# A change to a kernel

A Trainium2 kernel in Tile. Each change is traced through the code before it is run; then its result is given, and at the end why.

## The inputs

From the reference program:

~~~python
kernel_name = 'mk_seq_postln_d1_jaxref_r8_f17f9a'
_drawn_inputs = setup_inputs
def setup_inputs(seed: int=0):
    np.random.seed(seed)
    _w = jnp.asarray
    def _L0_attn_setup():
        import jax, jax.numpy as jnp
        import numpy as np
        H, KV, HD, HID = (32, 8, 128, 512)
        THETA, FACTOR, HI_FF, LO_FF, ORIG_MAX = (500000.0, 8.0, 4.0, 1.0, 1024)
        def _llama3_inv_freq():
            inv = 1.0 / THETA ** (np.arange(0, HD, 2, dtype=np.float64) / HD)
            wavelen = 2.0 * np.pi / inv
            low_wl = ORIG_MAX / LO_FF
            high_wl = ORIG_MAX / HI_FF
            smooth = (ORIG_MAX / wavelen - LO_FF) / (HI_FF - LO_FF)
            scaled = np.where(wavelen > low_wl, inv / FACTOR, inv)
            mid = (wavelen <= low_wl) & (wavelen >= high_wl)
            scaled = np.where(mid, (1 - smooth) * inv / FACTOR + smooth * inv, scaled)
            return scaled.astype(np.float32)
        def _rope_cos_sin(T):
            inv = _llama3_inv_freq()
            pos = np.arange(T, dtype=np.float32)
            freqs = pos[:, None] * inv[None, :]
            emb = np.concatenate([freqs, freqs], axis=-1)
            return (jnp.asarray(np.cos(emb)), jnp.asarray(np.sin(emb)))
        def _rotate_half(x):
            x1, x2 = jnp.split(x, 2, axis=-1)
            return jnp.concatenate([-x2, x1], axis=-1)
        key = jax.random.key(seed)
        ks = jax.random.split(key, 5)
        s = 1.0 / np.sqrt(HID)
        return {'x': jax.random.normal(ks[0], (1, 256, HID), jnp.float32), 'wq': jax.random.normal(ks[1], (HID, H * HD), jnp.float32) * s, 'wk': jax.random.normal(ks[2], (HID, KV * HD), jnp.float32) * s, 'wv': jax.random.normal(ks[3], (HID, KV * HD), jnp.float32) * s, 'wo': jax.random.normal(ks[4], (H * HD, HID), jnp.float32) * s}
    _L0_attn_in = _L0_attn_setup()
    def _L0_ffn_setup():
        import jax, jax.numpy as jnp
        import numpy as np
        RMS_EPS = 1e-05
        key = jax.random.key(seed)
        k1, k2, k3, k4 = jax.random.split(key, 4)
        B, S, H, I = (1, 256, 512, 1792)
        x = jax.random.normal(k1, (B, S, H), dtype=jnp.float32)
        ln_w = jnp.ones((H,), dtype=jnp.float32)
        gate_w = jax.random.normal(k2, (I, H), dtype=jnp.float32) * 0.02
        up_w = jax.random.normal(k3, (I, H), dtype=jnp.float32) * 0.02
        down_w = jax.random.normal(k4, (H, I), dtype=jnp.float32) * 0.02
        return {'x': x, 'ln_w': ln_w, 'gate_w': gate_w, 'up_w': up_w, 'down_w': down_w}
    _L0_ffn_in = _L0_ffn_setup()
    _d = {'L0_attn_x': _L0_attn_in['x'], 'L0_attn_wq': _L0_attn_in['wq'], 'L0_attn_wk': _L0_attn_in['wk'], 'L0_attn_wv': _L0_attn_in['wv'], 'L0_attn_wo': _L0_attn_in['wo'], 'L0_ffn_ln_w': _L0_ffn_in['ln_w'], 'L0_ffn_gate_w': _L0_ffn_in['gate_w'], 'L0_ffn_up_w': _L0_ffn_in['up_w'], 'L0_ffn_down_w': _L0_ffn_in['down_w']}
    _x0 = _d['L0_attn_x']
    _d['L0_attn_x'] = jax.random.normal(jax.random.fold_in(jax.random.key(seed), 1), (1, 1024, 512), dtype=_x0.dtype)
    del _x0
    return _d
def setup_inputs(seed=0):
    import zlib
    import numpy as np
    out = dict(_drawn_inputs(seed))
    spreads = {'L0_ffn_ln_w': (1.0, 0.2)}
    factors = {}
    for name, (base, spread) in spreads.items():
        noise = np.random.default_rng([zlib.crc32(name.encode()), seed]).standard_normal(out[name].shape)
        drawn = base * np.exp(spread * noise) if base else spread * noise
        out[name] = jnp.asarray(drawn.astype(out[name].dtype))
    for name, factor in factors.items():
        out[name] = (out[name] * factor).astype(out[name].dtype)
    return out
~~~

## The kernel

This version passes the check below. Parts that the changes do not touch are left out, as marked.

~~~python
import math
from collections import deque
from contextlib import ExitStack
import concourse.bass as bass
import concourse.tile as tile
from concourse import mybir
from concourse._compat import with_exitstack
from concourse.masks import make_identity
F32 = mybir.dt.float32
BF16 = mybir.dt.bfloat16
AF = mybir.ActivationFunctionType
ALU = mybir.AluOpType
AX = mybir.AxisListType
PSUM = bass.MemoryType.PSUM
P = 128
T = 1024
HID = 512
OH = HID // 2
HEADS = 32
KV = 8
HD = 128
REP = HEADS // KV
INNER = 1792
NT = T // P
NC = HID // P
NI = INNER // P
W = 512
Q = 32
B = P // Q
EPS = 1e-5
MASKED = 3.0e38
ORDER = [7, 1, 5, 3, 4, 2, 6, 0]
REGION = 10
TURNED = 8
ISSUED = 12
LANDED = 3
NORMED = 4
STATISTICS = 1
FACTORS = 3
TURN = 0.5
COPY = 5
PAIR = 7
HEAVY = 33 + 36 + NT // 2 * PAIR
HELD = 1
KEPT = PAIR
PLAIN = [0, 1, KV * REP // 2 - 1]
BY = {0: 12, KV - 1: 3}
MOST = 2.5
STEP = 3.5
LAG = 7
EARLIER = 0
LEAST = 2
# ... lines 53 to 69 left out
):
    nc = tc.nc
    scale = 1.0 / math.sqrt(HD)
    def pool(name, bufs, **kw):
        return ctx.enter_context(tc.tile_pool(name=name, bufs=bufs, **kw))
    const = pool("const", 1)
    small = pool("small", 6)
    wide = pool("wide", 1)
    qp = pool("qp", 1)
    wp = pool("wp", 12)
    cp = pool("cp", 9)
    ps_s = pool("ps_s", 2, space=PSUM)
    ps_m = pool("ps_m", 4, space=PSUM)
    def matmul(*args, **kw):
        tc.keep_in_program_order(nc.tensor.matmul(*args, **kw))
    def turn(dst, src):
        tc.keep_in_program_order(nc.tensor.transpose(dst, src, ident))
    def pair(name):
        return ps_s.tile([P, 2 * W], F32, tag="pair", name=name)
    def mbank(name):
        return ps_m.tile([P, W], F32, tag="mbank", name=name)
    def stat(tag, name):
        return small.tile([P, 1], F32, tag=tag, name=name)
    def rows(name):
        return wp.tile([P, W], F32, tag="w", name=name)
    def piece(name):
        return cp.tile([P, T], F32, tag="c", name=name)
    x_in, sums, res = x, [], [None] * NT
    for k in range(NT // 2):
        t = const.tile([P, 7, OH], F32, tag=f"sums{k}", name=f"sums{k}")
# ... lines 100 to 103 left out
    ident = const.tile([P, P], F32, tag="ident", name="ident")
    make_identity(nc, ident)
    eps = const.tile([P, 2], F32, tag="eps", name="eps")
    nc.gpsimd.memset(eps[:, 0:1], EPS)
    nc.gpsimd.memset(eps[:, 1:2], EPS * EPS)
    lnw = const.tile([P, NC], F32, tag="lnw", name="lnw")
    mvs = const.tile([P, NT, 2], F32, tag="mvs", name="mvs")
    rs = const.tile([P, 2, NT], F32, tag="rs", name="rs")
    def statistics(i, mv, name):
        parts = small.tile([P, 6], F32, tag="bn", name=f"{name}_bn{i}")
        nc.vector.bn_stats(parts, res[i])
        nc.vector.bn_aggr(mv, parts)
    with ExitStack() as att:
        ap = att.enter_context(tc.tile_pool(name="ap", bufs=2))
        xy = att.enter_context(tc.tile_pool(name="xy", bufs=1))
        mask = xy.tile([P, T], BF16, tag="mask", name="mask")
# ... lines 120 to 130 left out
        blocks = wide.tile([P, 7, NC // 2, W], F32, tag="wide", name="blocks")
# ... lines 132 to 134 left out
        xs, ys = (
            xy.tile([P, REGION * B * P], F32, tag=n, name=n) for n in ("turned", "moved")
        )
        wvs, wks, wqs, wos, sums_of = {}, {}, {}, {}, {}
        def load_wv(g):
            if g == KV:
                return
            t = rows(f"wv{g}").rearrange("p (c f) -> p c f", c=NC)
            src = wv[:, g * HD : (g + 1) * HD]
            nc.sync.dma_start(t, src.rearrange("(c p) f -> p c f", p=P))
            wvs[g] = t
        def load_wk(g):
            if g == KV:
                return
            t = ap.tile([P, NC, HD], F32, tag="wk", bufs=1, name=f"wk{g}")
            src = wk[:, g * HD : (g + 1) * HD]
            nc.sync.dma_start(t, src.rearrange("(c p) f -> p c f", p=P))
            nc.gpsimd.tensor_scalar(t, t, -scale, 1.0, ALU.mult, ALU.mult)
            wks[g] = t
        def load_wq(n):
            if n >= HEADS:
                return
            t = rows(f"wq{n}").rearrange("p (c f) -> p c f", c=NC)
            src = wq[:, n * HD : (n + 1) * HD]
            nc.sync.dma_start(t, src.rearrange("(c p) f -> p c f", p=P))
            wqs[n] = t
        def weigh(n):
            if 2 * n >= HEADS or n in PLAIN:
                return
            a, b = wqs[2 * n], wqs[2 * n + 1]
            b11, b21, b12, b22 = a[:, :2], a[:, 2:], b[:, :2], b[:, 2:]
            t = ap.tile([P, 3, NC // 2, HD], F32, tag="uq", bufs=1, name=f"uq{n}")
            u1, u2, u4, u3 = t[:, 0], t[:, 1], t[:, 2], b12
            nc.gpsimd.tensor_tensor(u1, b12, b11, ALU.subtract)
            nc.gpsimd.tensor_tensor(u3, b22, b12, ALU.subtract)
            nc.gpsimd.tensor_tensor(u2, b22, u1, ALU.subtract)
            nc.gpsimd.tensor_tensor(u4, b21, u2, ALU.subtract)
            sums_of[n] = b11, b21, b22, u1, u2, u3, u4
        def difference(w):
            nc.gpsimd.tensor_tensor(w[:, 2:], w[:, 2:], w[:, :2], ALU.subtract)
        def operands(w, even):
            x1, x2 = (s1, a22) if even else (a11, a12)
            return [(w[:, c], (x1 if c < 2 else x2)[:, c % 2]) for c in range(NC)]
        def load_wo(g):
            blocks = {}
            for r in range(2):
                for c in range(2):
                    t = rows(f"wo{g}_{r}{c}").rearrange("p (h f) -> p h f", h=2)
                    h0 = (g * REP + 2 * r) * HD
                    src = wo[h0 : h0 + 2 * HD, c * OH : (c + 1) * OH]
                    nc.sync.dma_start(t, src.rearrange("(h p) f -> p h f", p=P))
                    blocks[r, c] = t
            wos[g] = [blocks[k] for k in ((0, 0), (0, 1), (1, 0), (1, 1))]
            if 0 < g < KV - 1:
                weigh_wo(g)
        def weigh_wo(g):
            b11, b12, b21, b22 = wos[g]
            u1, u2, u4 = (
                rows(f"{n}_{g}").rearrange("p (h f) -> p h f", h=2)
                for n in ("u1", "u2", "u4")
            )
            u3 = b12
            nc.gpsimd.tensor_tensor(u1, b12, b11, ALU.subtract)
            nc.gpsimd.tensor_tensor(u3, b22, b12, ALU.subtract)
            nc.gpsimd.tensor_tensor(u2, b22, u1, ALU.subtract)
            nc.gpsimd.tensor_tensor(u4, b21, u2, ALU.subtract)
            wos[g] = (b11, b21, b22), (u1, u2, u3, u4)
        def load_x(k):
            for n in range(2):
                i = ORDER[2 * k + n]
                to = sums[k][:, 2:4, :] if n else sums[k][:, 1:7:5, :]
                src = x_in[i * P : (i + 1) * P, :]
                nc.sync.dma_start(to, src.rearrange("p (n f) -> p n f", n=2))
        def begin_sums(k):
            a1, _, _, a5, a6, a7, a3 = (sums[k][:, n, :] for n in range(7))
            nc.gpsimd.memset(a1, 0.0)
            nc.gpsimd.memset(sums[k][:, 4:6, :], 0.0)
            nc.gpsimd.tensor_tensor(a3, a3, a5, ALU.subtract)
        def load_block(queue_of, block, half, c):
            queue_of.dma_start(
                block[:, c % 2], x_t[c * P : (c + 1) * P, half * W : (half + 1) * W]
            )
# ... lines 217 to 238 left out
        kTs, vs = {}, {}
        held_q = qp.tile([P, 3, T // 2 // Q, REP, Q], F32, tag="q", name="queries")
        def queries(g, even):
            return held_q[:, (2 * g + even) % 3]
        nc.vector.tensor_tensor(s1, a21, a22, ALU.add)
        current = added = None
        def values(g, even):
            if g not in vs:
                vs[g] = piece(f"v{g}").rearrange("p (j f) -> p j f", j=NT)
            pv = mbank(f"v_ps{g}_{even}")
            for j in range(NT // 2):
                for c, (w, x) in enumerate(operands(wvs[g], even)):
                    matmul(
                        pv[:, j * HD : (j + 1) * HD],
                        lhsT=x[:, j * P : (j + 1) * P],
                        rhs=w,
                        start=(c == 0),
                        stop=(c == NC - 1),
                    )
                if j == NT // 2 - 1:
                    nc.scalar.copy(
                        vs[g][:, 1 - even :: 2, :], pv.rearrange("p (j f) -> p j f", f=HD)
                    )
                    if even:
                        load_wv(g + 1)
                    else:
                        with tc.issue_after(added.ins):
                            difference(wvs[g])
                yield NC * HD / W
        def alike(t, dst):
            return t.rearrange("p (n q) -> p n q", q=dst.shape[-1])
        def rotate(dst, src, even, name):
            nonlocal added
            ts = slice(even * W, (even + 1) * W)
            b = ap.tile([P, W], F32, tag="rope_b", name=f"{name}_b{even}")
            def swapped():
                for to, of in ((slice(0, 64), slice(64, P)), (slice(64, P), slice(0, 64))):
                    nc.vector.tensor_tensor(
                        alike(b, dst)[to], src[of], alike(sin[:, ts], dst)[of], ALU.mult
                    )
            nc.vector.tensor_tensor(dst, src, alike(cos[:, ts], dst), ALU.mult)
            swapped()
            added = nc.gpsimd.tensor_tensor(dst, dst, alike(b, dst), ALU.add)
        chores = deque(), deque()
        def rotate_later(dst, even, name):
            ts = slice(even * W, (even + 1) * W)
            b = []
            def half(to, of):
                if not b:
                    b.append(ap.tile([P, W], F32, tag="rope_b", name=f"{name}_b{even}"))
                nc.vector.tensor_tensor(
                    alike(b[0], dst)[to], dst[of], alike(sin[:, ts], dst)[of], ALU.mult
                )
            def whole():
                nc.vector.tensor_tensor(dst, dst, alike(cos[:, ts], dst), ALU.mult)
                nc.gpsimd.tensor_tensor(dst, dst, alike(b[0], dst), ALU.add)
            low, high = slice(0, 64), slice(64, P)
            chores[even].extend([lambda: half(low, high), lambda: half(high, low), whole])
        def chore(behind=None):
            nonlocal current
            if current is None:
                current = next((c for c in chores if c), None)
            if current is None:
                return False
            with tc.issue_after(behind) if behind is not None else ExitStack():
                current.popleft()()
            if len(current) % 3 == 0:
                current = None
            return True
        def project(dst, w, even, name, diff=True):
            ps = mbank(f"{name}_ps{even}")
            for c, (w_c, x_c) in enumerate(operands(w, even)):
                matmul(ps, lhsT=w_c, rhs=x_c, start=(c == 0), stop=(c == NC - 1))
                if c < NC - 1:
                    yield 1
            rotate(dst, alike(ps, dst), even, name)
            if not even and diff:
                difference(w)
            yield 1
        def project_keys(g, even):
            if g not in kTs:
                kTs[g] = piece(f"kT{g}")
            dst = kTs[g].rearrange("p (n q) -> p n q", q=P)[:, 1 - even :: 2, :]
            yield from project(dst, wks[g], even, f"k{g}")
            if even and g > 0:
                load_wk(g + 1)
        def project_queries(g, head, even):
            dst = queries(g, even)[:, :, head, :]
            yield from project(dst, wqs[g * REP + head], even, f"q{g}_{head}", g > 0)
            if even and head % 2:
                for h in (head - 1, head):
                    load_wq((g + 1) * REP + h)
                weigh((g * REP + head) // 2 + 1)
        def project_two(g, n):
            b11, b21, b22, u1, u2, u3, u4 = sums_of[g * 2 + n]
            u = f"{g}_{n}"
            v = ap.tile([P, W], F32, tag="v", bufs=1, name=f"qv{u}")
            c11, c12, c21, c22 = (
                queries(g, even)[:, :, 2 * n + h, :] for even in range(2) for h in range(2)
            )
            v_q = alike(v, c11)
            ps = {}
            products = (
                (1, b11, a11), (2, b21, a12), (6, u2, s2), (5, u1, s1), (3, b22, s4),
                (7, u3, s3), (4, u4, a22),
            )
            for k, w, x in products:
                ps[k] = mbank(f"q{u}_p{k}")
                q = alike(ps[k], c11)
                for c in range(NC // 2):
                    matmul(
                        ps[k], lhsT=w[:, c], rhs=x[:, c], start=c == 0, stop=c == NC // 2 - 1
                    )
                    if c < NC // 2 - 1:
                        yield 1
                if k == 1:
                    nc.scalar.copy(v, ps[1])
                elif k == 2:
                    nc.vector.tensor_tensor(c11, q, v_q, ALU.add)
                    rotate_later(c11, 0, f"q{u}_0")
                elif k == 6:
                    nc.vector.tensor_tensor(v, ps[6], v, ALU.add)
                elif k == 5:
                    nc.vector.tensor_tensor(c12, q, v_q, ALU.add)
                elif k == 7:
                    nc.vector.tensor_tensor(v, ps[7], v, ALU.add)
                    nc.vector.tensor_tensor(c22, alike(ps[5], c22), v_q, ALU.add)
                    rotate_later(c22, 1, f"q{u}_1")
                elif k == 4:
                    nc.vector.tensor_tensor(c21, q, v_q, ALU.add)
                    rotate_later(c21, 1, f"q{u}_0")
                    for h in range(2):
                        load_wq((g + 1) * REP + 2 * n + h)
                    weigh(g * 2 + n + 1)
                else:
                    nc.vector.tensor_tensor(c12, q, c12, ALU.add)
                    rotate_later(c12, 0, f"q{u}_1")
                yield 1
        def projections(g):
            some = NT // 2 * NC * HD / W
            pieces = [(NC, project_keys(g, even)) for even in range(2)]
            pieces.append((some, values(g, 0)))
            for n in range(REP // 2):
                if g * 2 + n in PLAIN:
                    pieces += [(NC, project_queries(g, 2 * n + h, 0)) for h in range(2)]
                else:
                    pieces.append((PAIR * 2, project_two(g, n)))
            pieces.append((some, values(g, 1)))
            return pieces
        last_of_all = cleared = None
        def scores(g, t, kT, x):
            nonlocal last_of_all, cleared
            n, i, b = (t + 1) * Q, t // B, t % B
            full = (i + 1) * P
            u = f"{g}_{t}"
            s = pair(f"s{u}")
            for k0 in range(0, n, W):
                k1 = min(n, k0 + W)
                matmul(
                    s[:, k0:k1],
                    lhsT=queries(g, i % 2 == 0)[:, i // 2 * B + b].rearrange("p h q -> p (h q)"),
                    rhs=kT[:, k0:k1],
                    start=True,
                    stop=True,
                )
            low = stat("low", f"low{u}")
            extreme = nc.vector.tensor_tensor_reduce(
                out=s[:, :n],
                in0=s[:, :n],
                in1=mask[:, T - n :],
                scale=1.0,
                scalar=MASKED,
                op0=ALU.add,
                op1=ALU.min,
                accum_out=low,
            )
            for _ in range(2 if i == 0 else 1):
                chore(extreme.ins)
            p = piece(f"p{u}")
            if n < full:
                cleared = nc.gpsimd.memset(p[:, n:full], 0.0)
            total = stat("total", f"total{u}")
            nc.scalar.activation(
                p[:, :n], s[:, :n], AF.Exp, bias=low, scale=-1.0, accum_out=total
            )
            share = stat("share", f"share{u}")
            nc.vector.reciprocal(share, total)
            last_of_all = nc.scalar.activation(p[:, :n], p[:, :n], AF.Copy, scale=share)
            if x is None:
                return p[:, :full]
            nc.vector.transpose(
                x[:, :, :, b, :].rearrange("p b j q -> p j b q"),
                p[:, :full].rearrange("p (j b k) -> p j b k", b=B, k=Q),
            )
        def place(g, p, i):
            if g == KV - 1 and p in (0, 4):
                return f"spare{p}", 0, NT
            return ("moved", 0, i + 1) if p % 2 == 0 else ("moved", REGION - i - 1, REGION)
        def overlap(a, b):
            return a[0] == b[0] and a[1] < b[2] and b[1] < a[2]
        def part(region, p, i):
            n = (i + 1) * B * P
            return region[:, :n] if p % 2 == 0 else region[:, REGION * B * P - n :]
        spare = []
        def turned(g, p, i):
            if g == KV - 1 and p == NT - 1:
                return None
            if g == KV - 1 and p in (2, 4):
                x = spare[0][:, NT * B * P :][:, : (i + 1) * B * P]
            else:
                x = part(xs, p, i)
            return x.rearrange("p (b j t q) -> p b j t q", b=B, t=B, q=Q)
        def gather(g, p, i, x):
            if x is None:
                return part(ys, p, i)
            if g == KV - 1 and p == 0:
                spare.append(wide.tile([P, 7 * NC // 2 * W], F32, tag="wide", name="spare"))
# ... lines 456 to 472 left out
        whole = [False] * NT
# ... lines 474 to 476 left out
        def pin(ins):
            if draining:
                tc.keep_in_program_order(ins)
        def statistics(i):
            k = ORDER.index(i)
            parts = small.tile([P, 6], F32, tag="bn", name=f"ln1_bn{i}")
            pin(nc.vector.bn_stats(parts, res[i]))
            pin(nc.vector.bn_aggr(mvs[:, k, :], parts))
        def complete(i):
            whole[i] = True
            due_at[i] = now + STATISTICS
            if draining:
                statistics(i)
            else:
                unknown.append(i)
        def conclude(k):
            a = sums[k]
            a1, a2, a4, a5, a6, a7, a3 = (a[:, n, :] for n in range(7))
            add = nc.gpsimd.tensor_tensor
            add(a6, a1, a6, ALU.add)
            add(a1, a1, a2, ALU.add)
            add(a3, a3, a5, ALU.add)
            add(a2, a6, a3, ALU.add)
            add(a7, a6, a7, ALU.add)
            add(a4, a7, a4, ALU.add)
            add(a5, a7, a5, ALU.add)
# ... lines 503 to 522 left out
        def project_pair(g, k, oT):
            (b11, b21, b22), (u1, u2, u3, u4) = wos[g]
            a11, a12, a21, a22 = (t[:, n * 2 * P :][:, : 2 * P] for t in oT for n in range(2))
            s = ap.tile([P, 3, 2 * P], F32, tag="os", bufs=1, name=f"os{g}_{k}")
# ... lines 527 to 554 left out
        held, both = [], {}
        class Late:
            def __init__(self, g, i, y, at, unturned):
                nonlocal queue
                if unturned:
                    self.at = at + TURNED
                else:
                    queue = max(at + TURNED, queue) + ISSUED
                    self.at = queue + LANDED
                self.weighed = False
                self.place = place(g, ORDER.index(i), i)
                self.left = self.units(g, i)
                self.work = self.pieces(g, i, y, unturned)
            @staticmethod
            def units(g, i):
                p = ORDER.index(i)
                if g == KV - 1:
                    return i + 1 + REP
                return i + 1 + (PAIR if p % 2 and not Late.kept(g, p) else 0)
            @staticmethod
            def kept(g, p):
                return g == KV - 2 and p // 2 >= HELD
            def step(self):
                units = next(self.work, 0)
                self.left -= units
                return units
            def pieces(self, g, i, y, unturned):
# ... lines 582 to 606 left out
                k = p // 2
                first = (g, k) not in both
                if first and keep and k == 2:
                    both[g, k] = [rows(f"held{k}_{n}") for n in range(2)]
                elif first:
                    if keep:
                        t = piece(f"held{k}")
                    else:
                        t = ap.tile([P, 2 * W], F32, tag="oT", name=f"oT{u}")
# ... lines 616 to 629 left out
        class Early:
            def __init__(self, pieces, coming=()):
                self.total = sum(units for units, _ in pieces)
                self.known = self.total
                if coming is held:
                    self.total += (NT // 2 - HELD) * PAIR
                self.coming = coming
                self.work = self.steps(pieces)
                self.done = 0.0
            def steps(self, pieces):
                for _, piece_of in pieces:
                    yield from piece_of
                for _, piece_of in self.coming:
                    yield from piece_of
            def there(self):
                return self.known + sum(units for units, _ in self.coming)
            def step(self):
                assert self.done < self.there()
                units = next(self.work)
                self.done += units
                return units
        now = queue = 0.0
        late, tiles = deque(), []
        def make_room(g, p, i):
            nonlocal now
            for l in tiles:
                while overlap(l.place, place(g, p, i)) and not l.weighed:
                    now += l.step()
        def deal(early, limit, coming, weights, must, cap):
# ... lines 659 to 669 left out
            while now + 0.5 < end:
# ... lines 671 to 679 left out
                now += units
        def run(until, early, pace, must=0, least=0, limit=None):
            nonlocal now
            limit = early.total if limit is None else limit
            filled = 0
            while now < until or filled < least:
# ... lines 686 to 695 left out
                filled += units
            while early.done < must:
                now += early.step()
        keys, even_keys, odd_values, *pieces = [piece_of for _, piece_of in projections(0)]
        for piece_of in [pieces[0], keys, pieces[1], even_keys, *pieces[2:REP], odd_values]:
            for _ in piece_of:
                pass
        with tc.issue_after(added.ins):
            for a in range(REP):
                difference(wqs[a])
            load_wk(1)
            weigh_wo(0)
        for g in range(KV):
            todo, own, odd = [], 0, math.inf
            if g == 0:
                todo.append((NT // 2 * NC * HD / W, values(0, 1)))
            for a in range(REP):
                if (g * REP + a) // 2 in PLAIN:
                    todo.append((NC, project_queries(g, a, 1)))
            needed = sum(units for units, _ in todo)
            if g + 1 < KV:
                odd = sum(units for units, _ in todo) + 3 * NC + 11
                todo += projections(g + 1)
            if g == KV - 1:
                own = sum(units for units, _ in todo)
            early = Early(todo, held if g == KV - 1 else ())
            slots = T // Q
# ... lines 723 to 728 left out
            for p, i in enumerate(ORDER):
                while p % 4 == 0 and (chores[0] or (p and chores[1])):
                    chore()
                if g == KV - 1 and p == 1:
                    load_wo(g)
                if g == 0 and p == 1:
                    for a in ((s3, a11, a21), (s2, s1, a11), (s4, a12, s2)):
                        chores[0].append(lambda a=a: nc.vector.tensor_tensor(*a, ALU.subtract))
                if g == 0 and 0 < p <= NT // 2:
                    with tc.issue_after(cleared.ins):
                        begin_sums(p - 1)
# ... lines 740 to 774 left out
        normed = wide.tile([P, 7, T], F32, tag="wide", name="normed")
        nT = normed[:, :NC]
        def factors(k0, k1):
            var = mvs[:, k0:k1, 1]
            with tc.issue_after(last_of_all.ins):
                nc.scalar.activation(rs[:, 0, k0:k1], var, AF.Sqrt, bias=eps[:, 0:1])
                nc.scalar.activation(
                    rs[:, 1, k0:k1], var, AF.Sqrt, bias=eps[:, 1:2], scale=1.0 + EPS
                )
            pin(nc.vector.reciprocal(rs[:, :, k0:k1], rs[:, :, k0:k1]))
        def norm(k, n):
            tc.keep_in_program_order(
                nc.vector.tensor_scalar(
                    n,
                    res[ORDER[k]],
                    mvs[:, k, 0:1],
                    rs[:, 1, k : k + 1],
                    ALU.subtract,
                    ALU.mult,
                )
            )
# ... lines 796 to 810 left out
        def begin_norm():
# ... lines 812 to 822 left out
            else:
                n = ap.tile([P, W], F32, tag="rope_b", name=f"n{ORDER[begun]}")
# ... lines 825 to 854 left out
    with ExitStack() as ffn:
        gp = ffn.enter_context(tc.tile_pool(name="gp", bufs=2))
        fp = ffn.enter_context(tc.tile_pool(name="fp", bufs=1))
        half = NC // 2
# ... lines 859 to 861 left out
        ns = qp.tile([P, 6, T], F32, tag="q", name="ns")
# ... lines 863 to 882 left out
        def product(out, w, x):
            for c in range(half):
                matmul(
                    out,
                    lhsT=w[:, c, :],
                    rhs=x[:, c, :],
                    start=(c == 0),
                    stop=(c == half - 1),
                )
            return out
        def lower(m, k, w):
            pb = pair(f"pb{k}_{m}")
            p4 = product(pb[:, W:], w[6], a22)
            p5 = product(pb[:, :W], w[3], s1)
            return p5, p4
        def first_lower(wg, wu):
            pbs = [pair(f"pb{k}_0") for k in "gu"]
            def some(pb, w, k0, k1):
                product(pb[:, W + k0 * P : W + k1 * P], w[6], a22[:, :, k0 * P : k1 * P])
            late = ORDER[-2] - NT // 2
# ... lines 903 to 912 left out
            n = gp.tile([P, W], F32, tag="v4", name=f"n{ORDER[-1]}")
# ... lines 914 to 918 left out
        def strassen(m, k, w, p5, p4, c11, c12, c21, c22):
            b11, b21, b22, u1, u2, u3, u4 = w
            u = f"{k}_{m}"
            def bank(name):
                return mbank(f"{name}{u}")
            def kept(tag):
                return gp.tile([P, W], F32, tag=tag, name=f"{tag}{u}")
            p1, p2 = product(bank("p1"), b11, a11), product(bank("p2"), b21, a12)
            p1s, v2, v3, v4 = kept("p1s"), kept("v2"), kept("v3"), kept("v4")
            nc.scalar.copy(p1s, p1)
            nc.vector.tensor_tensor(c11, p2, p1s, ALU.add)
            p6 = product(bank("p6"), u2, s2)
            nc.vector.tensor_tensor(v2, p6, p1s, ALU.add)
            nc.vector.tensor_tensor(v4, p5, v2, ALU.add)
            p7 = product(bank("p7"), u3, s3)
            nc.vector.tensor_tensor(v3, p7, v2, ALU.add)
            nc.vector.tensor_tensor(c22, p5, v3, ALU.add)
            nc.vector.tensor_tensor(c21, v3, p4, ALU.subtract)
            p3 = product(bank("p3"), b22, s4)
            nc.vector.tensor_tensor(c12, p3, v4, ALU.add)
        hT = {}
        places = [normed[:, k] for k in range(NC, 7)] + [ns[:, k] for k in (4, 5)]
        wd, us = [], []
        own = fp.tile([P, 9, OH], F32, tag="us", name="us")
        room = [t[:, n, :] for t in sums for n in (4, 5, 6)] + [own[:, n, :] for n in range(9)]
        def weigh_rows(c):
            (b11, b12), (b21, b22) = ((w[:, :OH], w[:, OH:]) for w in (wd[c], wd[c + NI // 2]))
            u1, u2, u4 = (room.pop() for _ in range(3))
            nc.gpsimd.tensor_tensor(u1, b12, b11, ALU.subtract)
            nc.gpsimd.tensor_tensor(b12, b22, b12, ALU.subtract)
            nc.gpsimd.tensor_tensor(u2, b22, u1, ALU.subtract)
            nc.gpsimd.tensor_tensor(u4, b21, u2, ALU.subtract)
            us.append((b11, b21, b22, u1, u2, b12, u4))
        for m in range(NI // 2):
# ... lines 953 to 960 left out
            for k in (m, m + NI // 2):
# ... lines 962 to 965 left out
                else:
                    hT[k] = fp.tile([P, T], F32, tag=f"h{k}", name=f"hT{k}")
            at = [(m, t0), (m + NI // 2, t0), (m, t1), (m + NI // 2, t1)]
            gs = [
                fp.tile([P, W], F32, tag=f"g{n}", name=f"g{n}_{m}") for n in range(4)
# ... lines 971 to 978 left out
            if m == 1:
                t = piece("wd")
                wd += [rows(f"wd{k}") for k in range(NI - 2)] + [t[:, :W], t[:, W:]]
                with tc.issue_after(loaded.ins):
                    for k in range(NI):
                        c = k // 2 + k % 2 * NI // 2
                        nc.sync.dma_start(wd[c], down_t[c * P : (c + 1) * P, :])
# ... lines 986 to 1001 left out
        NH = NI // 2
        for i in range(NT // 2):
# ... lines 1004 to 1018 left out
            def kept(tag):
                return gp.tile([P, W], F32, tag=tag, name=f"{tag}d{i}")[:, :OH]
            x1, x2 = res[i], res[i + NT // 2]
            x11, x12, x21, x22 = x1[:, :OH], x1[:, OH:], x2[:, :OH], x2[:, OH:]
            p1s, v2, v3, v4 = kept("p1s"), kept("v2"), kept("v3"), kept("v4")
            parts = [small.tile([P, 2, 6], F32, tag=f"bn2{n}", name=f"ln2_bn{i}_{n}") for n in range(2)]
            def into(x, y, engine=nc.vector):
                engine.tensor_tensor(x, y, x, ALU.add)
            def finish(n):
                k, x = i + n * NT // 2, (x1, x2)[n]
                mv = small.tile([P, 2], F32, tag="mv", name=f"ln2_mv{k}")
# ... lines 1030 to 1033 left out
                o = fp.tile([P, W], F32, tag=f"g{i % 2 * 2 + n}", name=f"o{k}")
# ... lines 1035 to 1092 left out
def kernel(**inputs):
# ... lines 1094 to 1115 left out
    args = [
        nc.dram_tensor(k, a.shape, mybir.dt.from_np(a.dtype), kind="ExternalInput").ap()
        for k, a in arrays.items()
    ]
    out = nc.dram_tensor("out", (T, HID), F32, kind="ExternalOutput").ap()
# ... lines 1121 to 1125 left out
~~~

## The check

Each version is built for the chip and then run in the instruction-level simulator with its race detector on. The run must end, and the outputs must be finite and agree with the reference within bounds. A version can fail by a data race, a semaphore race, a deadlock, NaN or inf, wrong values, a read of memory that it has not written, or a refusal by the build. The simulator fills memory that was never written with NaN and refuses most reads of bytes that still belong to an earlier tile. Tile gives a tile its slot at its first write; tiles of one tag take their slots in the order in which the code first writes them, while other ready work may be reordered; a deadlock over slots is found when the kernel is built.

## Change 1, to the kernel above

~~~diff
--- before.py
+++ after.py
@@ -76,8 +76,8 @@
     small = pool("small", 6)
     wide = pool("wide", 1)
     qp = pool("qp", 1)
-    wp = pool("wp", 12)
-    cp = pool("cp", 9)
+    wp = pool("wp", 11)
+    cp = pool("cp", 10)
     ps_s = pool("ps_s", 2, space=PSUM)
     ps_m = pool("ps_m", 4, space=PSUM)
     def matmul(*args, **kw):
@@ -146,32 +146,46 @@
         def load_wk(g):
             if g == KV:
                 return
-            t = ap.tile([P, NC, HD], F32, tag="wk", bufs=1, name=f"wk{g}")
+            t = rows(f"wk{g}").rearrange("p (c f) -> p c f", c=NC)
             src = wk[:, g * HD : (g + 1) * HD]
             nc.sync.dma_start(t, src.rearrange("(c p) f -> p c f", p=P))
             nc.gpsimd.tensor_scalar(t, t, -scale, 1.0, ALU.mult, ALU.mult)
             wks[g] = t
         def load_wq(n):
-            if n >= HEADS:
-                return
             t = rows(f"wq{n}").rearrange("p (c f) -> p c f", c=NC)
             src = wq[:, n * HD : (n + 1) * HD]
             nc.sync.dma_start(t, src.rearrange("(c p) f -> p c f", p=P))
             wqs[n] = t
-        def weigh(n):
-            if 2 * n >= HEADS or n in PLAIN:
+        steps = []
+        for g in range(KV - 2):
+            steps.append(("kv"[g % 2], g + 1, g + 2))
+            steps += [("q", 2 * n, 2 * n + 1) for n in (2 * g + 2, 2 * g + 3)]
+        steps += [("k", KV - 1)] + [("q", n, n + 1) for n in (HEADS - 4, HEADS - 2)]
+        def load(s):
+            if s < len(steps):
+                kind, *which = steps[s]
+                for n in which:
+                    {"q": load_wq, "k": load_wk, "v": load_wv}[kind](n)
+        def weigh(s):
+            if s >= len(steps):
                 return
-            a, b = wqs[2 * n], wqs[2 * n + 1]
+            kind, *which = steps[s]
+            if len(which) < 2 or kind == "q" and which[0] // 2 in PLAIN:
+                return
+            a, b = ({"q": wqs, "k": wks, "v": wvs}[kind][n] for n in which)
             b11, b21, b12, b22 = a[:, :2], a[:, 2:], b[:, :2], b[:, 2:]
-            t = ap.tile([P, 3, NC // 2, HD], F32, tag="uq", bufs=1, name=f"uq{n}")
+            t = ap.tile([P, 3, NC // 2, HD], F32, tag="uq", bufs=1, name=f"uq{s}")
             u1, u2, u4, u3 = t[:, 0], t[:, 1], t[:, 2], b12
             nc.gpsimd.tensor_tensor(u1, b12, b11, ALU.subtract)
             nc.gpsimd.tensor_tensor(u3, b22, b12, ALU.subtract)
             nc.gpsimd.tensor_tensor(u2, b22, u1, ALU.subtract)
             nc.gpsimd.tensor_tensor(u4, b21, u2, ALU.subtract)
-            sums_of[n] = b11, b21, b22, u1, u2, u3, u4
+            sums_of[s] = b11, b21, b22, u1, u2, u3, u4
+        def step_done(s):
+            load(s + 2)
+            weigh(s + 1)
         def difference(w):
-            nc.gpsimd.tensor_tensor(w[:, 2:], w[:, 2:], w[:, :2], ALU.subtract)
+            return nc.gpsimd.tensor_tensor(w[:, 2:], w[:, 2:], w[:, :2], ALU.subtract)
         def operands(w, even):
             x1, x2 = (s1, a22) if even else (a11, a12)
             return [(w[:, c], (x1 if c < 2 else x2)[:, c % 2]) for c in range(NC)]
@@ -242,7 +256,9 @@
             return held_q[:, (2 * g + even) % 3]
         nc.vector.tensor_tensor(s1, a21, a22, ALU.add)
         current = added = None
+        SOME = NT // 2 * NC * HD / W
         def values(g, even):
+            nonlocal added
             if g not in vs:
                 vs[g] = piece(f"v{g}").rearrange("p (j f) -> p j f", j=NT)
             pv = mbank(f"v_ps{g}_{even}")
@@ -259,11 +275,13 @@
                     nc.scalar.copy(
                         vs[g][:, 1 - even :: 2, :], pv.rearrange("p (j f) -> p j f", f=HD)
                     )
-                    if even:
-                        load_wv(g + 1)
+                    if even and g == 0:
+                        load_wv(1)
+                    elif even:
+                        load(1)
                     else:
                         with tc.issue_after(added.ins):
-                            difference(wvs[g])
+                            added = difference(wvs[g])
                 yield NC * HD / W
         def alike(t, dst):
             return t.rearrange("p (n q) -> p n q", q=dst.shape[-1])
@@ -279,8 +297,8 @@
             nc.vector.tensor_tensor(dst, src, alike(cos[:, ts], dst), ALU.mult)
             swapped()
             added = nc.gpsimd.tensor_tensor(dst, dst, alike(b, dst), ALU.add)
-        chores = deque(), deque()
-        def rotate_later(dst, even, name):
+        chores = deque(), deque(), deque()
+        def rotate_later(dst, even, name, when):
             ts = slice(even * W, (even + 1) * W)
             b = []
             def half(to, of):
@@ -293,7 +311,7 @@
                 nc.vector.tensor_tensor(dst, dst, alike(cos[:, ts], dst), ALU.mult)
                 nc.gpsimd.tensor_tensor(dst, dst, alike(b[0], dst), ALU.add)
             low, high = slice(0, 64), slice(64, P)
-            chores[even].extend([lambda: half(low, high), lambda: half(high, low), whole])
+            chores[when].extend([lambda: half(low, high), lambda: half(high, low), whole])
         def chore(behind=None):
             nonlocal current
             if current is None:
@@ -320,71 +338,98 @@
                 kTs[g] = piece(f"kT{g}")
             dst = kTs[g].rearrange("p (n q) -> p n q", q=P)[:, 1 - even :: 2, :]
             yield from project(dst, wks[g], even, f"k{g}")
-            if even and g > 0:
-                load_wk(g + 1)
+            if even and g == KV - 1:
+                step_done(steps.index(("k", g)))
         def project_queries(g, head, even):
             dst = queries(g, even)[:, :, head, :]
             yield from project(dst, wqs[g * REP + head], even, f"q{g}_{head}", g > 0)
-            if even and head % 2:
-                for h in (head - 1, head):
-                    load_wq((g + 1) * REP + h)
-                weigh((g * REP + head) // 2 + 1)
-        def project_two(g, n):
-            b11, b21, b22, u1, u2, u3, u4 = sums_of[g * 2 + n]
-            u = f"{g}_{n}"
-            v = ap.tile([P, W], F32, tag="v", bufs=1, name=f"qv{u}")
-            c11, c12, c21, c22 = (
-                queries(g, even)[:, :, 2 * n + h, :] for even in range(2) for h in range(2)
-            )
-            v_q = alike(v, c11)
+            if g == 0 and even and head == REP - 1:
+                weigh(0)
+        def project_two(s):
+            b11, b21, b22, u1, u2, u3, u4 = sums_of[s]
+            kind, *which = steps[s]
+            u = f"{kind}{which[0]}"
+            v = ap.tile([P, W], F32, tag="v", bufs=1, name=f"sv{u}")
+            def out(n, even):
+                k = which[n]
+                if kind == "q":
+                    return queries(k // REP, even)[:, :, k % REP, :]
+                if k not in (of := {"k": kTs, "v": vs}[kind]):
+                    t = piece(f"{kind}{k}")
+                    of[k] = t if kind == "k" else t.rearrange("p (j f) -> p j f", j=NT)
+                t = of[k].rearrange("p (n q) -> p n q", q=P) if kind == "k" else of[k]
+                return t[:, 1 - even :: 2, :]
+            def done(n, even):
+                if kind == "q":
+                    rotate_later(out(n, even), even, f"{u}_{n}", even)
+                elif kind == "k":
+                    rotate_later(out(n, even), even, f"{u}_{n}", 2 * n)
+            def put(dst, a, b):
+                nc.vector.tensor_tensor(dst, alike(a, dst), b, ALU.add)
             ps = {}
             products = (
                 (1, b11, a11), (2, b21, a12), (6, u2, s2), (5, u1, s1), (3, b22, s4),
                 (7, u3, s3), (4, u4, a22),
             )
             for k, w, x in products:
-                ps[k] = mbank(f"q{u}_p{k}")
-                q = alike(ps[k], c11)
-                for c in range(NC // 2):
-                    matmul(
-                        ps[k], lhsT=w[:, c], rhs=x[:, c], start=c == 0, stop=c == NC // 2 - 1
-                    )
-                    if c < NC // 2 - 1:
-                        yield 1
+                ps[k] = mbank(f"{u}_p{k}")
+                if kind == "v":
+                    for j in range(NT // 2):
+                        for c in range(NC // 2):
+                            matmul(
+                                ps[k][:, j * P : (j + 1) * P],
+                                lhsT=x[:, c, j * P : (j + 1) * P],
+                                rhs=w[:, c],
+                                start=c == 0,
+                                stop=c == NC // 2 - 1,
+                            )
+                        if j == 1:
+                            yield 1
+                else:
+                    for c in range(NC // 2):
+                        matmul(
+                            ps[k], lhsT=w[:, c], rhs=x[:, c], start=c == 0, stop=c == NC // 2 - 1
+                        )
+                        if c < NC // 2 - 1:
+                            yield 1
                 if k == 1:
                     nc.scalar.copy(v, ps[1])
                 elif k == 2:
-                    nc.vector.tensor_tensor(c11, q, v_q, ALU.add)
-                    rotate_later(c11, 0, f"q{u}_0")
+                    put(c := out(0, 0), ps[2], alike(v, c))
+                    done(0, 0)
                 elif k == 6:
                     nc.vector.tensor_tensor(v, ps[6], v, ALU.add)
                 elif k == 5:
-                    nc.vector.tensor_tensor(c12, q, v_q, ALU.add)
+                    put(c := out(1, 0), ps[5], alike(v, c))
+                elif k == 3:
+                    put(c := out(1, 0), ps[3], c)
+                    done(1, 0)
                 elif k == 7:
                     nc.vector.tensor_tensor(v, ps[7], v, ALU.add)
-                    nc.vector.tensor_tensor(c22, alike(ps[5], c22), v_q, ALU.add)
-                    rotate_later(c22, 1, f"q{u}_1")
-                elif k == 4:
-                    nc.vector.tensor_tensor(c21, q, v_q, ALU.add)
-                    rotate_later(c21, 1, f"q{u}_0")
-                    for h in range(2):
-                        load_wq((g + 1) * REP + 2 * n + h)
-                    weigh(g * 2 + n + 1)
+                    put(c := out(1, 1), ps[5], alike(v, c))
+                    done(1, 1)
                 else:
-                    nc.vector.tensor_tensor(c12, q, c12, ALU.add)
-                    rotate_later(c12, 0, f"q{u}_1")
+                    put(c := out(0, 1), ps[4], alike(v, c))
+                    done(0, 1)
+                    step_done(s)
                 yield 1
         def projections(g):
-            some = NT // 2 * NC * HD / W
-            pieces = [(NC, project_keys(g, even)) for even in range(2)]
-            pieces.append((some, values(g, 0)))
-            for n in range(REP // 2):
-                if g * 2 + n in PLAIN:
-                    pieces += [(NC, project_queries(g, 2 * n + h, 0)) for h in range(2)]
+            s, pieces = 3 * (g - 1), []
+            if g == 1:
+                pieces += [(SOME, values(1, even)) for even in range(2)]
+            if g < KV - 1:
+                pieces.append((PAIR * 2, project_two(s)))
+            else:
+                pieces += [(NC, project_keys(g, even)) for even in range(2)]
+            for n in (2 * g, 2 * g + 1):
+                s += 1
+                if n in PLAIN:
+                    pieces += [(NC, project_queries(g, 2 * (n % 2) + h, 0)) for h in range(2)]
                 else:
-                    pieces.append((PAIR * 2, project_two(g, n)))
-            pieces.append((some, values(g, 1)))
+                    pieces.append((PAIR * 2, project_two(s)))
             return pieces
+        def first_queries(g):
+            return {1: 3, KV - 1: 2}.get(g, 1)
         last_of_all = cleared = None
         def scores(g, t, kT, x):
             nonlocal last_of_all, cleared
@@ -606,9 +651,7 @@
                         yield 1
                 k = p // 2
                 first = (g, k) not in both
-                if first and keep and k == 2:
-                    both[g, k] = [rows(f"held{k}_{n}") for n in range(2)]
-                elif first:
+                if first:
                     if keep:
                         t = piece(f"held{k}")
                     else:
@@ -696,26 +739,34 @@
                 filled += units
             while early.done < must:
                 now += early.step()
-        keys, even_keys, odd_values, *pieces = [piece_of for _, piece_of in projections(0)]
-        for piece_of in [pieces[0], keys, pieces[1], even_keys, *pieces[2:REP], odd_values]:
+        for piece_of in (
+            project_queries(0, 0, 0),
+            project_keys(0, 0),
+            project_queries(0, 1, 0),
+            project_keys(0, 1),
+            project_queries(0, 2, 0),
+            project_queries(0, 3, 0),
+            values(0, 0),
+        ):
             for _ in piece_of:
                 pass
         with tc.issue_after(added.ins):
             for a in range(REP):
                 difference(wqs[a])
-            load_wk(1)
-            weigh_wo(0)
+            load(0)
         for g in range(KV):
             todo, own, odd = [], 0, math.inf
             if g == 0:
-                todo.append((NT // 2 * NC * HD / W, values(0, 1)))
+                todo.append((SOME, values(0, 1)))
             for a in range(REP):
                 if (g * REP + a) // 2 in PLAIN:
                     todo.append((NC, project_queries(g, a, 1)))
             needed = sum(units for units, _ in todo)
             if g + 1 < KV:
-                odd = sum(units for units, _ in todo) + 3 * NC + 11
-                todo += projections(g + 1)
+                pieces = projections(g + 1)
+                todo += pieces
+                odd = sum(units for units, _ in todo) + 11
+                odd -= sum(units for units, _ in pieces[first_queries(g + 1) :])
             if g == KV - 1:
                 own = sum(units for units, _ in todo)
             early = Early(todo, held if g == KV - 1 else ())
@@ -727,7 +778,7 @@
             passed = 0.0
             due = now
             for p, i in enumerate(ORDER):
-                while p % 4 == 0 and (chores[0] or (p and chores[1])):
+                while p % 4 == 0 and (chores[0] or p and chores[1] or g % 2 == 0 and chores[2]):
                     chore()
                 if g == KV - 1 and p == 1:
                     load_wo(g)
@@ -736,6 +787,8 @@
                         chores[0].append(lambda a=a: nc.vector.tensor_tensor(*a, ALU.subtract))
                 if g == 0 and 0 < p <= NT // 2:
                     with tc.issue_after(cleared.ins):
+                        if p == 2:
+                            weigh_wo(0)
                         begin_sums(p - 1)
                 x = turned(g, p, i)
                 unturned = []
@@ -924,16 +977,16 @@
             def kept(tag):
                 return gp.tile([P, W], F32, tag=tag, name=f"{tag}{u}")
             p1, p2 = product(bank("p1"), b11, a11), product(bank("p2"), b21, a12)
-            p1s, v2, v3, v4 = kept("p1s"), kept("v2"), kept("v3"), kept("v4")
-            nc.scalar.copy(p1s, p1)
-            nc.vector.tensor_tensor(c11, p2, p1s, ALU.add)
+            v, v4 = kept("v"), kept("v4")
+            nc.scalar.copy(v, p1)
+            nc.vector.tensor_tensor(c11, p2, v, ALU.add)
             p6 = product(bank("p6"), u2, s2)
-            nc.vector.tensor_tensor(v2, p6, p1s, ALU.add)
-            nc.vector.tensor_tensor(v4, p5, v2, ALU.add)
+            nc.vector.tensor_tensor(v, p6, v, ALU.add)
+            nc.vector.tensor_tensor(v4, p5, v, ALU.add)
             p7 = product(bank("p7"), u3, s3)
-            nc.vector.tensor_tensor(v3, p7, v2, ALU.add)
-            nc.vector.tensor_tensor(c22, p5, v3, ALU.add)
-            nc.vector.tensor_tensor(c21, v3, p4, ALU.subtract)
+            nc.vector.tensor_tensor(v, p7, v, ALU.add)
+            nc.vector.tensor_tensor(c22, p5, v, ALU.add)
+            nc.vector.tensor_tensor(c21, v, p4, ALU.subtract)
             p3 = product(bank("p3"), b22, s4)
             nc.vector.tensor_tensor(c12, p3, v4, ALU.add)
         hT = {}
@@ -977,8 +1030,9 @@
             for g, h in zip(gs, hs):
                 nc.gpsimd.tensor_tensor(h, h, g, ALU.mult)
             if m == 1:
-                t = piece("wd")
-                wd += [rows(f"wd{k}") for k in range(NI - 2)] + [t[:, :W], t[:, W:]]
+                wd += [rows(f"wd{k}") for k in range(NI - 4)]
+                for t in (piece("wd0"), piece("wd1")):
+                    wd += [t[:, :W], t[:, W:]]
                 with tc.issue_after(loaded.ins):
                     for k in range(NI):
                         c = k // 2 + k % 2 * NI // 2
@@ -1017,10 +1071,12 @@
             for c in range(NH):
                 nc.vector.tensor_tensor(s4[c], a12[c], s2[c], ALU.subtract)
             def kept(tag):
-                return gp.tile([P, W], F32, tag=tag, name=f"{tag}d{i}")[:, :OH]
+                bufs = 1 if tag == "v2" else None
+                return gp.tile([P, W], F32, tag=tag, bufs=bufs, name=f"{tag}d{i}")[:, :OH]
             x1, x2 = res[i], res[i + NT // 2]
             x11, x12, x21, x22 = x1[:, :OH], x1[:, OH:], x2[:, :OH], x2[:, OH:]
-            p1s, v2, v3, v4 = kept("p1s"), kept("v2"), kept("v3"), kept("v4")
+            p1s, v2, v4 = kept("v"), kept("v2"), kept("v4")
+            v3 = v2
             parts = [small.tile([P, 2, 6], F32, tag=f"bn2{n}", name=f"ln2_bn{i}_{n}") for n in range(2)]
             def into(x, y, engine=nc.vector):
                 engine.tensor_tensor(x, y, x, ALU.add)
~~~

### Trace

1. The hunks in diff order:
 - `wp` (2 KiB tiles) goes from 12 to 11 bufs and `cp` (4 KiB) from 9 to 10.
 - `load_wk` moves from `ap` tag "wk" into tag "w". A `steps` list, `load`, `weigh(s)` and `step_done` replace per-head prefetch. `difference` returns its instruction.
 - `values` triggers `load_wv(1)` or `load(1)` and rebinds `added`.
 - `chores` becomes three deques, and `rotate_later` takes `when`.
 - `project_keys` and `project_queries` trigger steps; `project_two(s)` covers q, k and v. `projections` is rebuilt and `first_queries` is new.
 - held2 goes from two rows to one piece.
 - The prologue order, `odd`, the drain condition and the place of `weigh_wo(0)` change.
 - `strassen` folds p1s, v2 and v3 into "v". `wd` uses 10 rows and 2 pieces. In the down stage `v3 = v2`, with tag "v2" at one buf.

2. Space. `wp` −2 KiB, `cp` +4 KiB and "wk" −2 KiB sum to zero while `ap` is open. Later, `gp` falls from 4 tags × 2 × 2 KiB = 16 KiB to v 4 + v4 4 + v2 2 = 10 KiB, so 2 + 4 − 2 − 6 leaves the attention part level and the FFN part 4 KiB smaller. There is no growth.

3. The steps table. g=0 gives 0 `("k",1,2)`, 1 `("q",4,5)`, 2 `("q",6,7)`; g=1 gives 3 `("v",2,3)`; then 6 k3,4; 9 v4,5; 12 k5,6; 15 v6,7; 18 `("k",7)`; 19 q28,29; 20 q30,31. `projections(g)` starts at `s = 3 * (g - 1)`: g=1 runs 0, 1, 2; g=4 runs 9 (v4, v5); g=7 has keys at 18, step 19 as a product, and step 20 plain since 15 is in `PLAIN`. Keys 0 and values 0 come from the prologue, values 1 from `values(1, even)`. Each kT and v has a producer in a group before its use.

4. Is `sums_of[s]` set before it is unpacked? `weigh(0)` runs at `project_queries(0, 3, 1)`, after `load(0)`. `values(1, 1)` calls `load(1)`, then `project_two(0)` ends in `step_done(0)`: `load(2)`, `weigh(1)`. Step 8 loads 10 and weighs 9, which step 7 loaded. `step_done(17)` loads 19 and `weigh(18)` returns on `len(which) < 2`; `project_keys(7, 1)` calls `step_done(18)`: load 20, weigh 19. `weigh(20)` returns and the plain path uses `wqs[30]`, `wqs[31]`. The generator body unpacks lazily, so each entry exists.

5. Algebra of the product. The old c11, c12, c21, c22 were (head 0, even 0), (1, 0), (0, 1), (1, 1). The new `out(0,0)`, `out(1,0)`, `out(1,1)`, `out(0,1)` match at k = 2, 5/3, 7, 4. The second `put` for k=3 adds onto the first. With u4 = b21 − u2 the last sum is an addition, as written. Keys are scaled before `weigh`, and the form is linear in the weights.

6. Values by the same form: `lhsT=x[:, c, j * P : (j + 1) * P]`, `rhs=w[:, c]` gives tokens × 128 features into `ps[k][:, j*P...]`. Does a start flag break another group in the bank? The groups for j = 0..3 are closed one after another on disjoint columns; the Trainium skill says the flag clears bits, not data, so finished columns stay. `1 - even :: 2` matches the layout that `values` writes.

7. Walrus: `put(c := out(0, 0), ps[2], alike(v, c))` binds c before `alike` reads it, and the loop over c has ended. No deferred lambda captures that c. Each `tensor_tensor` here has at most one PSUM input: `put(c := out(1, 0), ps[3], c)` is PSUM plus SBUF.

8. Rotation of keys through chores. kT1 (odd group) goes to `chores[0]`, drained at p=0. kT2 goes to `chores[2]` through `2 * n`, drained on `g % 2 == 0 and chores[2]` at p=0 of g=2. The pairs (3,4) and (5,6) have the same parity. `chore` takes `chores[1]` first, but the loop continues until `chores[2]` is empty. Every extension is three items, so `len(current) % 3` stays valid.

9. Does step 0 read s2 before it is written? Its chores are queued at g=0 p=1 and one runs per `scores` call, so they are emitted by about slot 7 of 32. `project_two(0)` starts after 4+16+8 = 28 units and reads s2 after 4 more. The old order read it after 36. Early work totals 70 units over 32 slots, so about 15 to 20 units precede slot 7; `deal` and `run` are partly left out, but the margin is wide.

10. Query buffers. `queries(g+1, 1)` reuses the third of `queries(g, 0)`, so its first write must follow p=3. That write is in product k=7, at the twelfth unit. `odd` is now all units minus those from the first query piece, plus 11; `first_queries` gives 3, 1, 2 for g=1, the middle and 7, which are the true indices of the first query piece.

11. "w" slots. Start: wv0, wk0, four wq and four wo make 10. `load(0)` takes the eleventh and wk0's freed slot. wv1 follows wv0. At p=2 `weigh_wo(0)` wants three slots; wo0 4 + wk 2 + wv1 leave four once wq0–3 are spent. If some query matmuls come later in program order, can this lock? Those matmuls need nothing from u1, u2, u4, and the first `project_pair(0, …)` comes about 20 units after p=1 by `Late`, beyond the 20 `needed` units. Middle: wo 7 + two steps × 2 = 11, and `load(s + 2)` follows step s's last matmul. At g=7 p=1: wo6 7 + wq30,31 2, then wo7 4 needs both wq slots; only 8 units of queries precede their release. The old version also had two held rows here, so the pressure falls. The exact place of `load_wo(g+1)` is left out.

12. "c" slots. In g=2: kT2, v2, v3, kT3, kT4, `cos` and `sin` plus perhaps a late v1 is eight, leaving two for p. At g=7: kT7, v7, three held and four unturned p make nine. Ten suffice, and each ordinary p is consumed within its `scores` call.

13. FFN. In `strassen`, v is read by c11, rewritten by p6, read by v4, rewritten by p7, then read by c22 and c21; v4 keeps the old v2 for c12. `wd` gets 10 + 4 = 14 entries. In the down stage the lines that use v2 and v3 are left out; the alias is right only if v4 is formed before v3, as in `strassen`. Nothing printed contradicts that.

14. `added` is now a Pool instruction from `difference`; the NoSync edges behind it point backwards in program order. No cycle arises.

15. Weighing: no certain fault. The riskiest new demand is the exact fill of 11 "w" slots around `weigh_wo(0)`; it is closed by the four wq tiles spent by `project_queries(0, a, 1)`. The riskiest new access is the late rotation of the second key, closed by `g % 2 == 0 and chores[2]`. The remaining doubt is a slot cycle through unprinted scheduling lines. The forecast is a pass.

Verdict before the run: it passes the check (chance of passing: 79 in 100).

### Result

The version passed the check.

## Why change 1 passed

A near version deadlocked:

~~~text
DeadlockException: Deadlock detected!
Tile wd6_7525 (needed by I-7543, InstDMACopy from kernel.py::1038) is waiting for a slot of tag 'w' of pool 'wp' (bufs=11); all of that tag's slots are held by wd0_7519, wd10_7529, wd11_7530, wd1_7520, wd2_7521, wd3_7522, wd4_7523, wd5_7524, wd7_7526, wd8_7527, wd9_7528.
If the tiles on a line above must be live at the same time, raise bufs= for their tag or give some of them another tag.
  line 1176, in kernel: with tile.TileContext(nc) as tc:
~~~

From that version to this one:

~~~diff
--- before.py
+++ after.py
@@ -1031,6 +1031,7 @@
                 nc.gpsimd.tensor_tensor(h, h, g, ALU.mult)
             if m == 1:
-                t = piece("wd")
-                wd += [rows(f"wd{k}") for k in range(NI - 2)] + [t[:, :W], t[:, W:]]
+                wd += [rows(f"wd{k}") for k in range(NI - 4)]
+                for t in (piece("wd0"), piece("wd1")):
+                    wd += [t[:, :W], t[:, W:]]
                 with tc.issue_after(loaded.ins):
                     for k in range(NI):
~~~

The place where the near version broke is the load of the down-projection weights at `m == 1`. All `NI` = 14 entries of `wd` must be live together: `weigh_rows` pairs `wd[c]` with `wd[c + NI // 2]` and keeps slices of both in `us`. Change 1 cuts tag "w" to `wp = pool("wp", 11)`. The line that keeps it right is `wd += [rows(f"wd{k}") for k in range(NI - 4)]`: 10 rows in 11 slots. The other four entries are halves of two 4 KiB pieces, `piece("wd0")` and `piece("wd1")`, from the ten-slot `cp`.

The near version kept `range(NI - 2)`, 12 rows, and one piece. By `c = k // 2 + k % 2 * NI // 2` the DMAs write 0, 7, 1, 8, 2, 9, 3, 10, 4, 11, 5, 12, 6, 13; 12 and 13 lay in the piece, so wd6 is the twelfth row written. The message says exactly this: wd6 waits, and the other eleven rows hold every slot of the tag. The kernel before the change had 12 slots for the same 12 rows. The rule comes from the message and the code: tiles live at once in a tag may not exceed its bufs. Tile found it at build, so nothing would reach a chip.

The trace in hindsight. The forecast was right, but no step counted the decisive pair. Step 13 gives "`wd` gets 10 + 4 = 14 entries" and does not set the 10 rows against the 11 slots. Step 15 names `weigh_wo(0)` as the riskiest demand; the near message points to the `wd` rows.

Step 2 is false in "2 + 4 − 2 − 6", which sums to −2: the FFN part is −2 + 4 − 6 = −4 KiB, the total the step itself states.

Step 1 is false where it says that the prologue order changes: the old list, unpacked from `projections(0)`, ran the same seven pieces in the same order, and the change only writes them out. Step 3 is false in part: the prologue runs only `values(0, 0)`, while `values(0, 1)` runs in group 0's own `todo`, before and after the change.

Steps 9 (15 to 20 units before slot 7), 11 (placement of `load_wo` and the first `project_pair`) and 13 (uses of v2 and v3 in the down stage) rested on left-out lines or estimates. The pass settles the doubt about slot cycles at the build, and for the simulator the doubts about the late key rotation and the `v3 = v2` alias.

To carry over. When a change lowers a tag's bufs, recount every later user of that tag, in stages far from the edit too, and compare the tiles that must be live together with the new number of slots.
